# A change to a kernel

A Trainium2 kernel in raw Bass. Each change is traced through the code before it is run; then its result is given, and at the end why.

## The inputs

From the reference program:

~~~python
kernel_name = 'mk_metaformer_d1_conv_nhwc256_r4_3808c6'
~~~

The reference program's inputs, by name, type and shape:

~~~text
x: float32 [4, 32, 32, 64]
L0_conv_ln_g: float32 [64]
L0_conv_ln_b: float32 [64]
L0_conv_in_proj_w: float32 [256, 64]
L0_conv_conv_w: float32 [128, 4]
L0_conv_conv_b: float32 [128]
L0_conv_x_proj_w: float32 [36, 128]
L0_conv_dt_proj_w: float32 [128, 4]
L0_conv_dt_proj_b: float32 [128]
L0_conv_A_log: float32 [128, 16]
L0_conv_D: float32 [128]
L0_conv_out_proj_w: float32 [64, 128]
L0_conv_proj_w: float32 [64, 64]
L0_conv_proj_b: float32 [64]
L0_conv_skip_scale: float32 [1]
L0_ffn_gate_w: float32 [64, 8]
L0_ffn_gate_b: float32 [8]
L0_ffn_w1: float32 [8, 64, 256]
L0_ffn_b1: float32 [8, 256]
L0_ffn_w2: float32 [8, 256, 64]
L0_ffn_b2: float32 [8, 64]
~~~

## The kernel

This version passes the check below. Parts that the changes do not touch are left out, as marked.

~~~python
from contextlib import ExitStack
import concourse.bass as bass
from concourse import mybir
ALU = mybir.AluOpType
ACT = mybir.ActivationFunctionType
AX = mybir.AxisListType.X
F32 = mybir.dt.float32
BF16 = mybir.dt.bfloat16
I32 = mybir.dt.int32
P = 128
B, H, W, C = 4, 32, 32, 64
L = H * W
T = L // P
DI = 2 * C
N = 16
R = 4
TAPS = 4
HALF = 512
E, F = 8, 256
CAP = (B * L * 5 // 4 + E - 1) // E
ET = CAP // P
LN_C_EPS, LN_EPS = 1e-6, 1e-5
R_ONE, R_RES, R_PRB, R_ID, ROW = C, C + 1, 2 * C + 1, 2 * C + 2, 2 * C + 3
NOWHERE = 1 << 20
SENT = 16 * T
BC_ALONE = 16
CSLOTS = 4
class Chain:
    def __init__(self, eng, sem, turn, steps):
        self.eng, self.sem, self.base, self.steps, self.n = eng, sem, turn * steps, steps, 0
    def __call__(self, ins):
        self.n += 1
        assert self.n <= self.steps
        ins.then_inc(self.sem, 1)
        self.eng.wait_ge(self.sem, self.base + self.n)
    def end(self):
        assert self.n == self.steps, (self.n, self.steps)
def metaformer_layer(nc, x, ln_g, ln_b, in_proj_w, conv_w, conv_b, x_proj_w, dt_proj_w, dt_proj_b, A_log,
                     D, out_proj_w, proj_w, proj_b, skip_scale, gate_w, gate_b, w1, b1, w2, b2, out):
    x_dram = x.rearrange("b h w c -> (b h w) c").rearrange("(b t p) c -> b p t c", b=B, p=P)
    out_rows = out.rearrange("b h w c -> (b h w) c")
    out_dram = out_rows.rearrange("(b t p) c -> b p t c", b=B, p=P)
    slots_dram = nc.dram_tensor("slots", (E * CAP, ROW), F32, kind="Internal").ap()
    c_rows = nc.dram_tensor("c_rows", (B, N, L), F32, kind="Internal").ap()
    with ExitStack() as ctx:
        def sb(name, shape, dt=F32):
            return ctx.enter_context(nc.sbuf_tensor(name, shape, dt))
        def sem(name):
            return ctx.enter_context(nc.semaphore(name))
        Bp = ctx.enter_context(nc.psum_tensor("Bp", [P, L], F32))
        Cp = ctx.enter_context(nc.psum_tensor("Cp", [P, L], F32))
        Yp = ctx.enter_context(nc.psum_tensor("Yp", [P, L], F32))
        M0 = ctx.enter_context(nc.psum_tensor("M0", [P, HALF], F32))
        M1 = ctx.enter_context(nc.psum_tensor("M1", [P, HALF], F32))
        ident = sb("ident", [P, P])
        sel = sb("sel", [P, N, P])
        tri = sb("tri", [P, P], BF16)
        ones = sb("ones", [P, P], BF16)
        revc = sb("revc", [P, T, E])
        revi = sb("revi", [P, T, E], I32)
        ids = sb("ids", [P, B, T], I32)
        resets = sb("resets", [P, E, T + 1])
# ... lines 63 to 101 left out
        PW = sb("PW", [C + 1, C])
# ... lines 103 to 105 left out
        delta = sb("delta", [P, L])
        du = sb("du", [P, 2, L])
        bcs = sb("bcs", [P, 2, L])
# ... lines 109 to 112 left out
        xnT = sb("xnT", [P, L + 3])
        small = sb("small", [P, L], mybir.dt.uint8)
        tabs = sb("tabs", [P, L])
        trel = sb("trel", [P, L])
        te = sb("te", [P, L])
        dA = sb("dA", [P, 3, L])
        bx = sb("bx", [P, 2, L])
        h = sb("h", [P, 3, L])
        prod = sb("prod", [P, 4, L])
        csb = sb("csb", [P, CSLOTS, L])
        yt = sb("yt", [P, L])
        yt_free = yt
        bs = sb("bs", [P, 28, T])
        y2 = sb("y2", [P, T, C])
        bxm = sb("bxm", [P, T, C])
        n2 = sb("n2", [P, T, C + 1])
        bT = sb("bT", [C + 1, L])
# ... lines 130 to 135 left out
        before = sb("before", [P, E, T + 1], BF16)
        chosen = sb("chosen", [P, T], I32)
        slot = sb("slot", [P, T], I32)
        fill = sb("fill", [P, ROW])
        def within(buf, start, *dims):
            size = 1
            for d in dims:
                size *= d
            flat = buf[:, :, :].rearrange("p a l -> p (a l)")[:, start:start + size]
            names = "abcd"[:len(dims)]
            if len(dims) == 1:
                return flat
            return flat.rearrange(f"p ({' '.join(names)}) -> p {' '.join(names)}",
                                  **{k: d for k, d in zip(names[1:], dims[1:])})
        wi = within(dA, 0, 2, C)
        taps = within(dA, L, TAPS, C)
        squares = within(prod, 0, B * T, C)
        rows4 = within(h, 0, 4, ET, ROW)
        rows3 = within(csb, 0, 3, ET, ROW)
        rows1 = within(bx, 0, 1, ET, ROW)
        xe = [rows4[:, i] for i in range(4)] + [rows3[:, i] for i in range(3)] + [rows1[:, 0]]
        xT = within(prod, 0, 2, CAP)
        h0 = within(prod, 2 * CAP, 2, CAP)
        h1 = within(prod, 4 * CAP, 2, CAP)
        ye = within(dA, 0, 4, ET, C)
        yo = within(dA, 4 * ET * C, 2, ET, C)
        fin = within(dA, 2 * L, ET, C).bitcast(I32)
        x_first, x_rest = sem("x_first"), sem("x_rest")
        w_first, w_in, late_in = sem("w_first"), sem("w_in"), sem("late_in")
        pool_const, pool_init = sem("pool_const"), sem("pool_init")
        sel_done, taps_done = sem("sel_done"), sem("taps_done")
        c_stored = sem("c_stored")
        c_in = [sem(f"c_in{i}") for i in range(CSLOTS)]
        conv_tr, conv_ev, w_fold, w_tr, w_ev, w_mm, w_ready, aneg_done, a_exp = map(
            sem, "conv_tr conv_ev w_fold w_tr w_ev w_mm w_ready aneg_done a_exp".split())
        n_sum, n_mean, n_xm, n_sq, n_var, n_rstd, n_z = map(sem, "n_sum n_mean n_xm n_sq n_var n_rstd n_z".split())
        (f_z, f_tr, f_top, f_mx, f_xcr, f_mz, f_zr, f_silu, f_gate, f_skx, f_bc, f_row, f_dt, f_am, f_abs, f_exp, f_one, f_ln, f_sq, f_less, f_high, f_pick, f_delta, f_du) = map(sem, (
             "f_z f_tr f_top f_mx f_xcr f_mz f_zr f_silu f_gate f_skx f_bc f_row "
             "f_dt f_am f_abs f_exp f_one f_ln f_sq f_less f_high f_pick f_delta f_du").split())
        s_B, s_mul, s_dA, s_scan, s_pP, s_sum = map(sem, "s_B s_mul s_dA s_scan s_pP s_sum".split())
        (b_yt, b_yg, b_op, b_y2, b_sum, b_xm, b_sq, b_var, b_n2, b_tr, b_n2T, b_pr, b_t1, b_sum3, b_sq3,
         b_var3, b_h3, b_tr3, b_h3T, b_gate, b_ld, b_ex, b_oh, b_pos, b_idx, b_pool, b_dve, b_dve2, b_dve3, b_res, b_sent, l_dve, l_var, l_rstd) = map(sem, (
             "b_yt b_yg b_op b_y2 b_sum b_xm b_sq b_var b_n2 b_tr b_n2T b_pr b_t1 b_sum3 b_sq3 "
             "b_var3 b_h3 b_tr3 b_h3T b_gate b_ld b_ex b_oh b_pos b_idx b_pool b_dve b_dve2 b_dve3 b_res b_sent l_dve l_var l_rstd").split())
        fill_done = sem("fill_done")
        e_in = [sem(f"e_in{e}") for e in range(E)]
        e_out = [sem(f"e_out{i}") for i in range(2)]
        e_zero, e_tr, e_xT, e_up, e_h0, e_h1, e_dn, e_y, e_yo, e_dve, e_diff = map(sem, (
            "e_zero e_tr e_xT e_up e_h0 e_h1 e_dn e_y e_yo e_dve e_diff").split())
        def at(buf, b):
            return buf[:, b % 2, :]
        def at_half(buf, b, q):
            return buf[:, b % 2, q * HALF:(q + 1) * HALF]
        def at_tiles(buf, b):
            return buf[:, bass.ds(b, 1), :, :].rearrange("p b t c -> p (b t) c")
        def over(col, n):
            return col.unsqueeze(2).broadcast_to([P, col.shape[1], n])
        def first(b):
            return isinstance(b, int) and b == 0
        def last(g):
            return isinstance(g, int) and g == B - 1
        def back_bank(g, stage, q=0):
            if last(g):
                return {"turn": (M1[:, :], M0[:, :])[q], "proj": Bp[:, 0:HALF], "gate": Cp[:, 0:HALF]}[stage]
            return M1[:, :]
        def tiles(psum, n, k=T):
            return psum.rearrange("p (t c) -> p t c", t=k)[:, :, 0:n]
        HB = [slice(0, HALF), slice(HALF, L)]
        def bank(f, stage, q):
            if stage == "rows" or stage == "norm":
                return {"norm": (M0, M1), "rows": (M1, M0 if first(f) else M1)}[stage][q][:, :]
            if not first(f):
                return (M1 if (stage, q) == ("conv", 0) else M0)[:, :]
            return {"conv": Yp, "gate": Cp, "step": Yp}[stage][:, HB[q]]
        def spread_bank(n):
            return (Bp, Cp)[n % 2][:, :]
        block = ctx.enter_context(nc.Block())
        @block.sync
        def _(sp):
            sp.dma_start(xs_in[:, 0], x_dram[0]).then_inc(x_first, 16)
            for dst, src in ((wi[:, :, :], in_proj_w.rearrange("(h p) c -> p h c", p=P)), (cw[:, :], conv_w),
                             (gcol[:, :], ln_g.unsqueeze(1)), (bcol[:, :], ln_b.unsqueeze(1)),
                             (cb[:, :], conv_b.unsqueeze(1))):
                sp.dma_start(dst, src).then_inc(w_first, 16)
            for dst, src in ((dtb[:, :], dt_proj_b.unsqueeze(1)),
                             (xbc[:, :], x_proj_w[R:R + 2 * N, :]), (xdt[:, :], x_proj_w[0:R, :]),
                             (dtw[:, :], dt_proj_w), (alog[:, :], A_log), (Dcol[:, :], D.unsqueeze(1)),
                             (wo[:, :], out_proj_w), (pw[:, :], proj_w), (pb[:, :], proj_b.unsqueeze(0)),
                             (skcol[:, :], skip_scale.unsqueeze(0).broadcast_to([P, 1])),
                             (gskip[:, :], ln_g.unsqueeze(0).broadcast_to([P, C])),
                             (bskip[:, :], ln_b.unsqueeze(0).broadcast_to([P, C])),
                             (b1r[:, :], b1.rearrange("e (h f) -> (e h) f", h=2))):
                sp.dma_start(dst, src).then_inc(w_in, 16)
            sp.dma_start(xs_in[:, 1:B], x_dram[1:B].rearrange("b p t c -> p b t c")).then_inc(x_rest, 16)
            for dst, src in ((gw[0:C, :], gate_w), (gw[C:C + 1, :], gate_b.unsqueeze(0)),
                             (w1s[0:C, :, :], w1.rearrange("e c f -> c e f")),
                             (w2s[:, :, :, :], w2.rearrange("e (h f) c -> f e h c", h=2)),
                             (b2s[:, :, :], b2.unsqueeze(0).broadcast_to([P, E, C]))):
                sp.dma_start(dst, src).then_inc(late_in, 16)
            def store_rows(s):
                sp.wait_ge(f_row, 2 * s + 2)
                sp.dma_start(c_rows[s], bcs[N:2 * N, s % 2, :]).then_inc(c_stored, 16)
            store_rows(0)
            for s in range(B):
                sp.wait_ge(c_stored, 16 * (s + 1))
                for n in range(N):
                    k = N * s + n
                    if k >= CSLOTS:
                        sp.wait_ge(s_pP, k - CSLOTS + 1)
                    sp.dma_start(csb[:, k % CSLOTS, :], c_rows[s, n:n + 1, :].broadcast_to([P, L])
                                 ).then_inc(c_in[k % CSLOTS], 16)
                    if n == 13 and s + 1 < B:
                        store_rows(s + 1)
            sp.wait_ge(b_sent, 16 + SENT * B)
            for e in range(E):
                sp.dma_start(xe[e], slots_dram[e * CAP:(e + 1) * CAP, :].rearrange("(k p) r -> p k r", p=P)
                             ).then_inc(e_in[e], 16)
        @block.gpsimd
        def _(pool):
            po = nc.gpsimd
            po.memset(ident[:, :], 0.0).then_inc(pool_init, 1)
            po.memset(tri[:, :], 1.0).then_inc(pool_init, 1)
            po.memset(ones[:, :], 1.0)
# ... lines 259 to 287 left out
            po.dma_start(slots_dram.rearrange("(k p) r -> p k r", p=P),
                         fill[:, :].unsqueeze(1).broadcast_to([P, E * ET, ROW])).then_inc(b_sent, 16)
            def rstd(link, s, var_sum, o):
                link(po.tensor_tensor(s[:, o, :], s[:, var_sum, :], invC[:, 0:T], ALU.mult))
                link(po.tensor_tensor(s[:, o + 1, :], s[:, o, :], eps5[:, :], ALU.add))
                link(po.tensor_tensor(s[:, o + 2, :], s[:, o + 1, :], mhalf[:, 0:T], ALU.pow))
# ... lines 294 to 307 left out
            def scan(s, n):
                k = N * s + n
                pool.wait_ge(c_in[k % CSLOTS], 16 * (k // CSLOTS + 1))
                pool.wait_ge(s_scan, k + 1)
                if k >= 4:
                    pool.wait_ge(s_sum, k - 3)
                po.tensor_tensor(prod[:, k % 4, :], h[:, k % 3, :], csb[:, k % CSLOTS, :], ALU.mult).then_inc(s_pP, 1)
            def front(f, n):
                if n == 2:
                    if first(f):
                        pool.wait_ge(f_z, 1)
                        pool.wait_ge(w_fold, 1)
                    po.tensor_tensor(at_tiles(fz, f), at_tiles(fz, f), gskip[:, :].unsqueeze(1).broadcast_to([P, T, C]),
                                     ALU.mult)
                    pool.drain()
                    po.tensor_tensor(at_tiles(skx, f), at_tiles(fz, f), bskip[:, :].unsqueeze(1).broadcast_to([P, T, C]),
                                     ALU.add).then_inc(f_skx, 1)
                if n == 13:
                    pool.wait_ge(f_ln, f + 1)
                    po.tensor_tensor(tabs[:, :], yt_free[:, :], tabs[:, :], ALU.subtract).then_inc(f_less, 1)
                    po.tensor_tensor(trel[:, :], trel[:, :], at(du, f), ALU.add).then_inc(f_high, 1)
            def back(g, n):
                if last(g) and n in (4, 9):
                    k = n // 9
                    pool.wait_ge(l_var, k + 1)
                    po.tensor_tensor(bs[:, 10 * k + 5, :], bs[:, 10 * k + 4, :], mhalf[:, 0:T],
                                     ALU.pow).then_inc(l_rstd, 1)
                if not last(g) and n in (3, 8):
                    k = 0 if n == 3 else 1
                    pool.wait_ge((b_sum, b_sum3)[k], g + 1)
                    o = 10 * k
                    link = Chain(pool, b_pool, 2 * g + k, 4)
                    link(po.tensor_tensor(bs[:, o + 1, :], bs[:, o, :], invC[:, 0:T], ALU.mult))
                    src = (y2[:, :, :], rows[:, :, R_RES:R_RES + C])[k]
                    po.tensor_tensor(bxm[:, :, :], src, over(bs[:, o + 1, :], C), ALU.subtract).then_inc(b_xm, 1)
                    pool.wait_ge(b_xm, 2 * g + k + 1)
                    po.tensor_tensor((n2, rows)[k][:, :, 0:C], bxm[:, :, :], bxm[:, :, :],
                                     ALU.mult).then_inc((b_sq, b_sq3)[k], 1)
                    links[k] = link
                if not last(g) and n in (4, 9):
                    k = 0 if n == 4 else 1
                    o = 10 * k
                    pool.wait_ge((b_var, b_var3)[k], g + 1)
                    link = links[k]
                    rstd(link, bs, o + 2, o + 3)
                    link.end()
                    dst = (n2[:, :, 0:C], rows[:, :, 0:C])[k]
                    po.tensor_tensor(dst, bxm[:, :, :], over(bs[:, o + 5, :], C),
                                     ALU.mult).then_inc((b_n2, b_h3)[k], 1)
                if n == 16:
                    pool.wait_ge(b_idx, g + 1)
                    po.tensor_tensor(slot[:, :], chosen[:, :], zero[:, :], ALU.add)
                    pool.drain()
                    for t in range(T):
                        po.indirect_dma_start(slots_dram[:, :], bass.IndirectOffsetOnAxis(ap=slot[:, t:t + 1], axis=0),
                                              rows[:, t, :], None, bounds_check=last_slot,
                                              oob_is_err=False).then_inc(b_sent, 16)
                    po.dma_start(out_dram[bass.ds(g, 1)].rearrange("b p t c -> p (b t) c"),
                                 rows[:, :, R_RES:R_RES + C]).then_inc(b_res, 16)
# ... lines 367 to 371 left out
            def step(s, has_front, has_back):
                for n in range(16):
                    if has_back:
                        back(s - 1, n)
                    if has_front:
                        front(s + 1, n)
                    scan(s, n)
                if has_back:
                    back(s - 1, 16)
# ... lines 381 to 396 left out
        def _(act):
            ac = nc.scalar
            def act_set():
                ac.preload_act_table_set("natural_log_exp_and_others")
            def front(f, n):
# ... lines 402 to 425 left out
                else:
# ... lines 427 to 438 left out
                    if n == 7:
                        act.drain()
                        ac.activation(at(u, f), at(u, f), ACT.Silu).then_inc(f_silu, 1)
                        ac.activation(at(sz, f), at(sz, f), ACT.Silu).then_inc(f_gate, 1)
                        act_set()
                for q in range(2):
                    if n == (BC_ALONE if first(f) else 9 + q):
                        act.wait_ge(f_bc, 2 * f + q + 1)
                        if f >= 2 and q == 0:
                            act.wait_ge(c_stored, 16 * (f - 1))
                        ac.activation(bcs[:, f % 2, HB[q]], bank(f, "rows", q), ACT.Copy).then_inc(f_row, 1)
                if first(f) and n in (10, 11):
                    act.wait_ge(f_dt, n - 9)
                    ac.activation(tabs[:, HB[n - 10]], bank(f, "step", n - 10), ACT.Abs,
                                  bias=dtb[:, :]).then_inc(f_abs, 1)
                if first(f) and n == 11:
                    act.drain()
                    ac.activation(at(du, f), tabs[:, :], ACT.Exp, scale=-1.0).then_inc(f_exp, 1)
                if first(f) and n == 12:
                    act.wait_ge(f_one, 1)
                    ac.activation(tabs[:, :], bx[:, 0, :], ACT.Ln).then_inc(f_ln, 1)
                    ac.activation(te[:, :], at(du, f), ACT.Square, scale=0.5 ** 0.5).then_inc(f_sq, 1)
                if not first(f) and n in (10, 11):
                    q = n - 10
                    act.wait_ge(f_dt, 2 * f + q + 1)
                    ac.activation(tabs[:, HB[q]], bank(f, "step", q), ACT.Abs, bias=dtb[:, :])
                    ac.activation(trel[:, HB[q]], bank(f, "step", q), ACT.Relu, bias=dtb[:, :]).then_inc(f_am, 1)
                if not first(f) and n == 11:
                    act.drain()
                    if f >= 2:
                        act.wait_ge(s_mul, 16 * (f - 1))
                    ac.activation(at(du, f), tabs[:, :], ACT.Exp, scale=-1.0)
                    act.drain()
                    ac.activation(yt_free[:, :], at(du, f), ACT.Copy, bias=1.0)
                if not first(f) and n == 12:
                    act.drain()
                    ac.activation(tabs[:, :], yt_free[:, :], ACT.Ln)
                    ac.activation(yt_free[:, :], yt_free[:, :], ACT.Copy, bias=-1.0).then_inc(f_ln, 1)
                    ac.activation(te[:, :], at(du, f), ACT.Square, scale=0.5 ** 0.5).then_inc(f_sq, 1)
            def decay(s, n):
                if n >= 3:
                    act.wait_ge(s_scan, 16 * s + n - 2)
                elif not first(s):
                    act.wait_ge(s_scan, 16 * s - (15 - n) % 3)
                ac.activation(dA[:, n % 3, :], delta[:, :], ACT.Exp, scale=aneg[:, n:n + 1]).then_inc(s_dA, 1)
            def scan(s, n):
                if n + 2 < 16:
                    decay(s, n + 2)
            def back(g, n):
                if n in (5, 6, 10, 11):
                    k, q = n // 10, (n - 5) % 5
                    act.wait_ge((b_tr, b_tr3)[k], 2 * g + q + 1)
                    ac.activation(bT[:, HB[q]], back_bank(g, "turn", q)[0:C + 1], ACT.Copy).then_inc((b_n2T, b_h3T)[k], 1)
                if n == 14:
                    act.wait_ge(b_ld, g + 1)
                    ac.activation(lex[:, :, :], ld[:, :, :], ACT.Exp).then_inc(b_ex, 1)
            ac.preload_act_table(ACT.Silu)
            def input_norm(k, b0, b1):
                act.wait_ge(n_xm, k + 1)
                ac.activation(squares[:, b0 * T:b1 * T, :], fz[:, b0:b1].rearrange("p b t c -> p (b t) c"),
                              ACT.Square).then_inc(n_sq, 1)
# ... lines 500 to 507 left out
            act.wait_ge(aneg_done, 1)
            def step(s, has_front, has_back):
                act.wait_ge(f_delta, s + 1)
                decay(s, 0)
                decay(s, 1)
                for n in range(16):
                    scan(s, n)
                    if has_back and n < 10:
                        back(s - 1, n)
                    if has_front:
                        front(s + 1, n)
                    if has_back and n >= 10:
                        back(s - 1, n)
# ... lines 521 to 526 left out
            def channels(e):
                act.wait_ge(e_tr, e + 1)
                if e >= 2:
                    act.wait_ge(e_up, 2 * (e - 1))
                ac.activation(xT[0:C, e % 2, :], Bp[0:C, 0:CAP], ACT.Copy).then_inc(e_xT, 1)
# ... lines 532 to 543 left out
        def _(pe):
            te_ = nc.tensor
            idn = ident[:, :]
            def conv_weights():
                pe.wait_ge(w_first, 16 * 5)
                pe.wait_ge(pool_const, 1)
                te_.transpose(Cp[0:C, 256:384], wi[:, 1, :], idn)
                pe.wait_ge(taps_done, 1)
                te_.transpose(Cp[:, 0:128], taps[:, 0:2, :].rearrange("p k c -> p (k c)"), idn)
                te_.transpose(Cp[:, 128:256], taps[:, 2:4, :].rearrange("p k c -> p (k c)"), idn).then_inc(conv_tr, 1)
            def other_weights():
                te_.transpose(Bp[:, 384:416], xbc[:, :], ident[0:2 * N, 0:2 * N])
                te_.transpose(Bp[0:R, 512:640], dtw[:, :], idn)
                te_.transpose(Bp[:, 640:704], wo[:, :], ident[0:C, 0:C])
                te_.transpose(Bp[0:C, 704:768], pw[:, :], ident[0:C, 0:C])
                te_.transpose(Bp[:, 768:784], b1r[:, :], ident[0:2 * E, 0:2 * E]).then_inc(w_tr, 1)
            def weight_products():
                pe.wait_ge(w_ev, 1)
                te_.matmul(Bp[:, 0:P], xdt[:, :], dtwT[:, :], start=True, stop=True)
                te_.matmul(Bp[0:C + 1, 784:784 + C], gfold[:, :], pwT[:, :], start=True, stop=False)
                te_.matmul(Bp[0:C + 1, 784:784 + C], last1[:, :], pb[:, :], start=False, stop=True).then_inc(w_mm, 1)
                pe.wait_ge(w_ready, 1)
            def front(f, n):
                if n == 0:
                    pe.wait_ge(f_z, f + 1)
                    pe.wait_ge(f_row, 2 * f)
                    if f >= 2:
                        pe.wait_ge(f_am, 2 * f - 2)
                    for q in range(2):
                        for t in range(4):
                            ins = te_.transpose(bank(f, "norm", q)[0:C + 1, t * P:(t + 1) * P], zt[:, 4 * q + t, :],
                                                idn)
                        ins.then_inc(f_tr, 1)
                if n in (2, 3):
                    q = n - 2
                    pe.wait_ge(f_top, 2 * f + q + 1)
                    if q == 1 and not (isinstance(f, int) and f <= 1):
                        pe.wait_ge(b_y2, f - 1)
                    if first(f):
                        pe.wait_ge(conv_ev, 1)
                    dst = bank(f, "conv", q)
                    te_.matmul(dst, tapA[:, :], xnT[:, q * HALF:(q + 1) * HALF], start=True, stop=False)
                    te_.matmul(dst, tapB[:, :], xnT[:, 2 + q * HALF:2 + (q + 1) * HALF], start=False,
                               stop=True).then_inc(f_mx, 1)
                if n in (4, 5):
                    q = n - 4
                    if not first(f):
                        pe.wait_ge((f_xcr, f_zr)[q], 2 * f - q)
                    te_.matmul(bank(f, "gate", q), wzT[:, :], xnT[0:C, 3 + q * HALF:3 + (q + 1) * HALF], start=True,
                               stop=True).then_inc(f_mz, 1)
                if n in (8, 9) and not (first(f) and n == 9):
                    for q in ((0, 1) if first(f) else (n - 8,)):
                        if q == 0:
                            pe.wait_ge(f_silu, f + 1)
                            if f >= 2:
                                pe.wait_ge(b_t1, f - 1)
                        elif not first(f):
                            pe.wait_ge(f_row, 2 * f + 1)
                        te_.matmul(bank(f, "rows", q), bcT[:, :, :].rearrange("p k r -> p (k r)"), at_half(u, f, q),
                                   start=True, stop=True).then_inc(f_bc, 1)
                if n in (9, 10):
                    q = n - 9
                    if first(f):
                        pe.wait_ge(f_silu, f + 1)
                    else:
                        if q == 0:
                            pe.wait_ge(f_zr, 2 * f)
                        else:
                            pe.wait_ge(f_am, 2 * f - 1)
                    te_.matmul(bank(f, "step", q), wdt[:, :], at_half(u, f, q), start=True, stop=True).then_inc(f_dt, 1)
            def spread(s, n):
                if s or n >= 2:
                    pe.wait_ge(s_scan, 16 * s + n - 1)
                for q in range(2):
                    ins = te_.matmul(spread_bank(n)[:, HB[q]], sel[:, n, :], bcs[:, s % 2, HB[q]], start=True, stop=True)
                ins.then_inc(s_B, 1)
            def add_state(s, n):
                pe.wait_ge(s_pP, 16 * s + n + 1)
                if n == 0 and not first(s):
                    pe.wait_ge(b_yt, s)
                for q in range(2):
                    ins = te_.matmul(Yp[:, HB[q]], idn, prod[:, (16 * s + n) % 4, HB[q]], start=(n == 0),
                                     stop=(n == 15), skip_group_check=True)
                ins.then_inc(s_sum, 1)
            def back(g, n):
                if n == 1:
                    pe.wait_ge(b_yg, g + 1)
                    for t in range(T):
                        ins = te_.matmul(M0[:, t * C:(t + 1) * C], yt[:, t * P:(t + 1) * P], woT[:, :], start=True,
                                         stop=True)
                    ins.then_inc(b_op, 1)
                if n in (4, 5, 10, 11):
                    k, q = n // 10, (n - 4) % 6
                    if q == 0:
                        pe.wait_ge((b_n2, b_h3)[k], g + 1)
                        pe.wait_ge((b_y2, b_t1)[k], g + 1)
                    else:
                        if not last(g):
                            pe.wait_ge((b_n2T, b_h3T)[k], 2 * g + 1)
                    src = (n2, rows)[k]
                    for t in range(4):
                        ins = te_.transpose(back_bank(g, "turn", q)[0:C + 1, t * P:(t + 1) * P], src[:, 4 * q + t, 0:C + 1], idn)
                    ins.then_inc((b_tr, b_tr3)[k], 1)
                if n == 6:
                    for t in range(T):
                        if t == 0 and last(g):
                            pe.wait_ge(b_n2T, 2 * g + 1)
                        if t == (T // 2 if last(g) else 0):
                            pe.wait_ge(b_n2T, 2 * g + 2)
                        ins = te_.matmul(back_bank(g, "proj")[:, t * C:(t + 1) * C], bT[:, t * P:(t + 1) * P], PW[:, :], start=True,
                                         stop=True)
                    ins.then_inc(b_pr, 1)
                if n == 12:
                    pe.wait_ge(late_in, 16 * 5)
                    for t in range(T):
                        if t == 0 and last(g):
                            pe.wait_ge(b_h3T, 2 * g + 1)
                        if t == (T // 2 if last(g) else 0):
                            pe.wait_ge(b_h3T, 2 * g + 2)
                        ins = te_.matmul(back_bank(g, "gate")[:, t * E:(t + 1) * E], bT[:, t * P:(t + 1) * P], gw[:, :], start=True,
                                         stop=True)
                    ins.then_inc(b_gate, 1)
                if n == 14:
                    pe.wait_ge(b_oh, g + 1)
                    te_.matmul(M1[:, T * E:2 * T * E], tri[:, :], oh[:, :, 1:T + 1], start=True, stop=False,
                               skip_group_check=True)
                    te_.matmul(M1[:, T * E:2 * T * E], ones[:, :], before[:, :, 0:T], start=False, stop=True,
                               skip_group_check=True).then_inc(b_pos, 1)
            conv_weights()
            for n in range(7):
                front(0, n)
            pe.wait_ge(w_fold, 1)
            other_weights()
            weight_products()
            for n in (9, 10, 8):
                front(0, n)
            pe.wait_ge(sel_done, 1)
            def step(s, has_front, has_back):
                pe.wait_ge(f_row, 2 * s + 2)
                spread(s, 0)
                if has_back:
                    add_state(s - 1, 14)
                spread(s, 1)
                if has_back:
                    add_state(s - 1, 15)
                for n in range(16):
                    if has_front:
                        front(s + 1, n)
                    if has_front and n == 1:
                        pe.wait_ge(f_top, 2 * s + 4)
                    if has_front and n == 4:
                        pe.wait_ge(f_xcr, 2 * s + 1)
                    if has_front and n == 10:
                        pe.wait_ge(f_row, 2 * s + 4)
                    if has_back:
                        back(s - 1, n)
                    if n + 2 < 16:
                        spread(s, n + 2)
                    if 1 <= n < 15:
                        add_state(s, n - 1)
                if has_back:
                    back(s - 1, 16)
            step(0, True, False)
            for s in range(1, B - 1):
# ... lines 708 to 713 left out
            def turn(e):
                pe.wait_ge(e_in[e], 16)
                if e:
                    pe.wait_ge(e_xT, e)
                for k in range(ET):
                    ins = te_.transpose(Bp[0:C, k * P:(k + 1) * P], xe[e][:, k, 0:C], idn)
                ins.then_inc(e_tr, 1)
            def up(e):
                pe.wait_ge(e_xT, e + 1)
                for k, dst in enumerate((Cp, Yp)):
                    if e:
                        pe.wait_ge((e_h0, e_h1)[k], e)
                    for c in (slice(0, HALF), slice(HALF, CAP)):
                        ins = te_.matmul(dst[:, c], w1s[:, e, k * P:(k + 1) * P], xT[:, e % 2, c], start=True,
                                         stop=True)
                    ins.then_inc(e_up, 1)
            def down(e):
                pe.wait_ge(e_h0, e + 1)
                pe.wait_ge(e_h1, e + 1)
                if e >= 2:
                    pe.wait_ge(e_y, e - 1)
                for k in range(ET):
                    for i, hid in enumerate((h0, h1)):
                        ins = te_.matmul((M0, M1)[e % 2][:, k * C:(k + 1) * C], hid[:, e % 2, k * P:(k + 1) * P],
                                         w2s[:, e, i, :], start=(i == 0), stop=(i == 1))
                ins.then_inc(e_dn, 1)
# ... lines 740 to 755 left out
        def _(dve):
            ve = nc.vector
            X = mybir.AxisListType.X
            def input_sum(k, c):
                dve.wait_ge((x_first, x_rest)[k], 16)
                ve.reduce_sum(fs[:, 0, c], xs_in[:, :, :, :].rearrange("p b t c -> p (b t) c")[:, c, :],
                              X).then_inc(n_sum, 1)
            def input_squares(k, c):
                dve.wait_ge(n_sq, k + 1)
                ve.reduce_sum(fs[:, 2, c], squares[:, c, :], X).then_inc(n_var, 1)
            def normed_tiles(f):
                dve.wait_ge(n_z, 1 if first(f) else 2)
                ve.tensor_copy(zt[:, :, 0:C], at_tiles(fz, f)).then_inc(f_z, 1)
            def front(f, n):
                if n == 14:
                    if first(f):
                        dve.wait_ge(f_ln, 1)
                        ve.tensor_tensor(tabs[:, :], bx[:, 1, :], tabs[:, :], ALU.subtract).then_inc(f_less, 1)
                    dve.wait_ge(f_less, f + 1)
                    dve.wait_ge(f_sq, f + 1)
                    ve.tensor_scalar(small[:, :], at(du, f), 2.0 ** -10, None, ALU.is_lt)
                    dve.drain()
                    ve.copy_predicated(tabs[:, :], small[:, :], te[:, :]).then_inc(f_pick, 1)
                if n == 15:
                    dve.wait_ge(f_pick, f + 1)
                    dve.wait_ge(f_high, f + 1)
                    if not first(f):
                        dve.wait_ge(s_dA, 16 * f)
                    ve.tensor_tensor(delta[:, :], trel[:, :], tabs[:, :], ALU.subtract).then_inc(f_delta, 1)
                    dve.wait_ge(f_delta, f + 1)
                    ve.tensor_tensor(at(du, f), delta[:, :], at(u, f), ALU.mult).then_inc(f_du, 1)
            def drive(s, n):
                dve.wait_ge(s_B, 16 * s + n + 1)
                ve.tensor_tensor(spread_bank(n), spread_bank(n), at(du, s), ALU.mult).then_inc(s_mul, 1)
            def scan(s, n):
                k = N * s + n
                if k >= 3:
                    dve.wait_ge(s_pP, k - 2)
                dve.wait_ge(s_mul, k + 1)
                dve.wait_ge(s_dA, k + 1)
                ve.tensor_tensor_scan(h[:, k % 3, :], dA[:, n % 3, :], spread_bank(n), 0.0, ALU.mult,
                                      ALU.add).then_inc(s_scan, 1)
                if n + 1 < 16:
                    drive(s, n + 1)
            def last_norm(k, src, dst, done):
                link, o = Chain(dve, l_dve, k, 4), 10 * k
                link(ve.tensor_scalar(bs[:, o + 1, :], bs[:, o, :], 1.0 / C, None, ALU.mult))
                link(ve.tensor_tensor(bxm[:, :, :], src, over(bs[:, o + 1, :], C), ALU.subtract))
                link(ve.tensor_tensor(dst, bxm[:, :, :], bxm[:, :, :], ALU.mult))
                link(ve.reduce_sum(bs[:, o + 2, :], dst, X))
                link.end()
                ve.tensor_scalar(bs[:, o + 4, :], bs[:, o + 2, :], 1.0 / C, LN_EPS, ALU.mult, ALU.add).then_inc(l_var, 1)
                dve.wait_ge(l_rstd, k + 1)
                ve.tensor_tensor(dst, bxm[:, :, :], over(bs[:, o + 5, :], C), ALU.mult).then_inc(done, 1)
            def back(g, n):
                if n == 0:
                    dve.wait_ge(s_sum, 16 * g + 16)
                    ve.scalar_tensor_tensor(yt[:, :], at(u, g), Dcol[:, :], Yp[:, :], ALU.mult,
                                            ALU.add).then_inc(b_yt, 1)
                    dve.wait_ge(b_yt, g + 1)
                    dve.wait_ge(f_gate, g + 1)
                    ve.tensor_tensor(yt[:, :], yt[:, :], at(sz, g), ALU.mult).then_inc(b_yg, 1)
                if n == 2:
                    dve.wait_ge(b_op, g + 1)
                    dve.wait_ge(f_skx, g + 1)
                    ve.tensor_tensor(y2[:, :, :], tiles(M0[:, :], C), at_tiles(skx, g), ALU.add).then_inc(b_y2, 1)
                    dve.wait_ge(b_y2, g + 1)
                    ve.reduce_sum(bs[:, 0, :], y2[:, :, :], X).then_inc(b_sum, 1)
# ... lines 824 to 830 left out
                if n == 7:
# ... lines 832 to 835 left out
                    t1 = rows[:, :, R_RES:R_RES + C]
                    ve.tensor_tensor(t1, tiles(back_bank(g, "proj"), C), at_tiles(xs_in, g), ALU.add).then_inc(b_t1, 1)
                    dve.wait_ge(b_t1, g + 1)
                    ve.reduce_sum(bs[:, 10, :], t1, X).then_inc(b_sum3, 1)
# ... lines 840 to 842 left out
                if n == 13:
# ... lines 844 to 856 left out
                    ve.tensor_tensor_scan(before[:, :, :].rearrange("p e t -> p (e t)"),
                                          resets[:, :, :].rearrange("p e t -> p (e t)"),
                                          oh[:, :, :].rearrange("p e t -> p (e t)"), 0.0, ALU.mult,
                                          ALU.add).then_inc(b_oh, 1)
                    dve.wait_ge(b_oh, g + 1)
                    link(ve.tensor_copy(oh[:, :, 0:1], before[:, :, T:T + 1]))
                    link.end()
                if n == 15:
# ... lines 865 to 878 left out
                    link.end()
                    ve.tensor_tensor(chosen[:, :], bs[:, 26, :], bs[:, 25, :], ALU.add).then_inc(b_idx, 1)
            one, rest_of_x = slice(0, T), slice(T, B * T)
            ve.memset(w1s[C:P, :, :], 0.0)
            input_sum(0, one)
            dve.wait_ge(w_first, 16 * 5)
            for k in range(TAPS):
                ins = ve.tensor_scalar(taps[:, k, :], wi[:, 0, :], cw[:, k:k + 1], None, ALU.mult)
            ins.then_inc(taps_done, 1)
            input_squares(0, one)
            dve.wait_ge(conv_tr, 1)
# ... lines 890 to 897 left out
            ve.tensor_scalar(gskip[:, :], gskip[:, :], skcol[:, :], None, ALU.mult)
            ve.tensor_scalar(bskip[:, :], bskip[:, :], skcol[:, :], None, ALU.mult).then_inc(w_fold, 1)
            input_sum(1, rest_of_x)
            dve.wait_ge(w_tr, 1)
            for dst, src in ((bcT[:, :, :], Bp[:, 384:416].unsqueeze(1).broadcast_to([P, 4, 2 * N])), (dtwT[:, :], Bp[0:R, 512:640]), (woT[:, :], Bp[:, 640:704]),
                             (pwT[:, :], Bp[0:C, 704:768]), (b1c[:, :], Bp[:, 768:784])):
                ins = ve.tensor_copy(dst, src)
            ins.then_inc(w_ev, 1)
            dve.wait_ge(w_mm, 1)
            ve.tensor_copy(wdt[:, :], Bp[:, 0:P])
            ve.tensor_copy(PW[:, :], Bp[0:C + 1, 784:784 + C]).then_inc(w_ready, 1)
            ve.tensor_copy(sel[:, :, :], ident[:, 0:N].unsqueeze(2).broadcast_to([P, N, P])).then_inc(sel_done, 1)
            dve.wait_ge(a_exp, 1)
            ve.tensor_scalar(aneg[:, :], aneg[:, :], -1.0, None, ALU.mult).then_inc(aneg_done, 1)
            for q in range(2):
                dve.wait_ge(f_abs, q + 1)
                ve.tensor_scalar(trel[:, HB[q]], bank(0, "step", q), dtb[:, :], 0.0, ALU.add, ALU.max)
            input_squares(1, rest_of_x)
            dve.wait_ge(f_exp, 1)
            ve.tensor_scalar(bx[:, 0, :], at(du, 0), 1.0, None, ALU.add).then_inc(f_one, 1)
            dve.wait_ge(f_one, 1)
            ve.tensor_scalar(bx[:, 1, :], bx[:, 0, :], -1.0, None, ALU.add)
            ve.tensor_tensor(trel[:, :], trel[:, :], at(du, 0), ALU.add).then_inc(f_high, 1)
            dve.wait_ge(f_high, 1)
            for n in (14, 15):
                front(0, n)
            def step(s, has_front, has_back):
                dve.wait_ge(f_du, s + 1)
                drive(s, 0)
                if has_front:
                    normed_tiles(s + 1)
                for n in range(16):
                    scan(s, n)
                    if has_back:
                        back(s - 1, n)
                    if has_front:
                        front(s + 1, n)
                if has_back:
                    back(s - 1, 16)
# ... lines 937 to 944 left out
            for e in range(E):
# ... lines 946 to 948 left out
                ve.tensor_tensor(y, tiles((M0, M1)[e % 2][:, 0:ET * C], C, ET),
                                 b2s[:, e, :].unsqueeze(1).broadcast_to([P, ET, C]), ALU.add).then_inc(e_y, 1)
                dve.wait_ge(e_y, e + 1)
                link(ve.tensor_tensor(y, y, xe[e][:, :, R_PRB:R_PRB + 1].broadcast_to([P, ET, C]), ALU.mult))
                ve.tensor_tensor(diff, y, y, ALU.subtract).then_inc(e_diff, 1)
                ve.tensor_scalar(cl, y, 1e4, -1e4, ALU.min, ALU.max)
                link(ve.tensor_tensor(ok, y, y, ALU.is_equal))
# ... lines 956 to 959 left out
                if e >= 2:
                    dve.wait_ge(e_out[e % 2], 16 * ET * (e // 2))
                ve.tensor_tensor(yo[:, e % 2], cl, xe[e][:, :, R_RES:R_RES + C], ALU.add).then_inc(e_yo, 1)
                link.end()
_INS = ['x', 'L0_conv_ln_g', 'L0_conv_ln_b', 'L0_conv_in_proj_w', 'L0_conv_conv_w', 'L0_conv_conv_b',
# ... lines 965 to 967 left out
_OUTS = [((4, 32, 32, 64), 'float32')]
def kernel(**inputs):
# ... lines 970 to 975 left out
    for name in _INS:
        a = _np.ascontiguousarray(inputs[name])
        arrays[f"in_{name}_dram"] = a
        args.append(nc.dram_tensor(f"in_{name}_dram", a.shape, _mybir.dt.from_np(a.dtype), kind="ExternalInput").ap())
    for i, (shape, dtype) in enumerate(_OUTS):
        dt = _mybir.dt.from_np(_np.dtype(dtype))
        args.append(nc.dram_tensor(f"out_{i}_dram", shape, dt, kind="ExternalOutput").ap())
# ... lines 983 to 987 left out
~~~

## The check

Each version is built for the chip and then run in the instruction-level simulator with its race detector on. The run must end, and the outputs must be finite and agree with the reference within bounds. A version can fail by a data race, a semaphore race, a deadlock, NaN or inf, wrong values, a read of memory that it has not written, or a refusal by the build. The simulator fills memory that was never written with NaN and refuses most reads of bytes that still belong to an earlier tile. The race detector takes semaphore waits and drains, with what follows from them, as order. Queue order serves between TensorE's matmuls and transposes, except in the row-tile case below; on another engine it does not order a compute instruction's write after an earlier compute instruction's read, whatever the distance. It also counts as data races, when nothing orders them, two engines on one PSUM bank and 32-partition quadrant, reads included; two matmuls from different row tiles of one tiling mode into one bank and quadrant; and two Pool instructions in which different Q7 cores both read or both write the same 16 partitions, the cores being counted from each operand's start partition. A wait on an engine's compute instruction covers its earlier compute instructions. Most reads of SBUF or PSUM bytes last written under another tensor's name are refused, padding included.

## Change 1, to the kernel above

~~~diff
--- before.py
+++ after.py
@@ -41,7 +41,7 @@
     out_rows = out.rearrange("b h w c -> (b h w) c")
     out_dram = out_rows.rearrange("(b t p) c -> b p t c", b=B, p=P)
     slots_dram = nc.dram_tensor("slots", (E * CAP, ROW), F32, kind="Internal").ap()
-    c_rows = nc.dram_tensor("c_rows", (B, N, L), F32, kind="Internal").ap()
+    bc_rows = nc.dram_tensor("bc_rows", (B, 2 * N, L), F32, kind="Internal").ap()
     with ExitStack() as ctx:
         def sb(name, shape, dt=F32):
             return ctx.enter_context(nc.sbuf_tensor(name, shape, dt))
@@ -53,7 +53,6 @@
         M0 = ctx.enter_context(nc.psum_tensor("M0", [P, HALF], F32))
         M1 = ctx.enter_context(nc.psum_tensor("M1", [P, HALF], F32))
         ident = sb("ident", [P, P])
-        sel = sb("sel", [P, N, P])
         tri = sb("tri", [P, P], BF16)
         ones = sb("ones", [P, P], BF16)
         revc = sb("revc", [P, T, E])
@@ -116,10 +115,10 @@
         trel = sb("trel", [P, L])
         te = sb("te", [P, L])
         dA = sb("dA", [P, 3, L])
-        bx = sb("bx", [P, 2, L])
         h = sb("h", [P, 3, L])
         prod = sb("prod", [P, 4, L])
         csb = sb("csb", [P, CSLOTS, L])
+        bsb = sb("bsb", [P, CSLOTS, L])
         yt = sb("yt", [P, L])
         yt_free = yt
         bs = sb("bs", [P, 28, T])
@@ -152,7 +151,7 @@
         squares = within(prod, 0, B * T, C)
         rows4 = within(h, 0, 4, ET, ROW)
         rows3 = within(csb, 0, 3, ET, ROW)
-        rows1 = within(bx, 0, 1, ET, ROW)
+        rows1 = within(bsb, 0, 1, ET, ROW)
         xe = [rows4[:, i] for i in range(4)] + [rows3[:, i] for i in range(3)] + [rows1[:, 0]]
         xT = within(prod, 0, 2, CAP)
         h0 = within(prod, 2 * CAP, 2, CAP)
@@ -163,8 +162,9 @@
         x_first, x_rest = sem("x_first"), sem("x_rest")
         w_first, w_in, late_in = sem("w_first"), sem("w_in"), sem("late_in")
         pool_const, pool_init = sem("pool_const"), sem("pool_init")
-        sel_done, taps_done = sem("sel_done"), sem("taps_done")
-        c_stored = sem("c_stored")
+        taps_done = sem("taps_done")
+        bc_stored = sem("bc_stored")
+        b_in = [sem(f"b_in{i}") for i in range(CSLOTS)]
         c_in = [sem(f"c_in{i}") for i in range(CSLOTS)]
         conv_tr, conv_ev, w_fold, w_tr, w_ev, w_mm, w_ready, aneg_done, a_exp = map(
             sem, "conv_tr conv_ev w_fold w_tr w_ev w_mm w_ready aneg_done a_exp".split())
@@ -172,7 +172,7 @@
         (f_z, f_tr, f_top, f_mx, f_xcr, f_mz, f_zr, f_silu, f_gate, f_skx, f_bc, f_row, f_dt, f_am, f_abs, f_exp, f_one, f_ln, f_sq, f_less, f_high, f_pick, f_delta, f_du) = map(sem, (
              "f_z f_tr f_top f_mx f_xcr f_mz f_zr f_silu f_gate f_skx f_bc f_row "
              "f_dt f_am f_abs f_exp f_one f_ln f_sq f_less f_high f_pick f_delta f_du").split())
-        s_B, s_mul, s_dA, s_scan, s_pP, s_sum = map(sem, "s_B s_mul s_dA s_scan s_pP s_sum".split())
+        s_mul, s_dA, s_scan, s_pP, s_sum = map(sem, "s_mul s_dA s_scan s_pP s_sum".split())
         (b_yt, b_yg, b_op, b_y2, b_sum, b_xm, b_sq, b_var, b_n2, b_tr, b_n2T, b_pr, b_t1, b_sum3, b_sq3,
          b_var3, b_h3, b_tr3, b_h3T, b_gate, b_ld, b_ex, b_oh, b_pos, b_idx, b_pool, b_dve, b_dve2, b_dve3, b_res, b_sent, l_dve, l_var, l_rstd) = map(sem, (
              "b_yt b_yg b_op b_y2 b_sum b_xm b_sq b_var b_n2 b_tr b_n2T b_pr b_t1 b_sum3 b_sq3 "
@@ -207,8 +207,6 @@
             if not first(f):
                 return (M1 if (stage, q) == ("conv", 0) else M0)[:, :]
             return {"conv": Yp, "gate": Cp, "step": Yp}[stage][:, HB[q]]
-        def spread_bank(n):
-            return (Bp, Cp)[n % 2][:, :]
         block = ctx.enter_context(nc.Block())
         @block.sync
         def _(sp):
@@ -234,17 +232,29 @@
                 sp.dma_start(dst, src).then_inc(late_in, 16)
             def store_rows(s):
                 sp.wait_ge(f_row, 2 * s + 2)
-                sp.dma_start(c_rows[s], bcs[N:2 * N, s % 2, :]).then_inc(c_stored, 16)
+                sp.dma_start(bc_rows[s], bcs[0:2 * N, s % 2, :]).then_inc(bc_stored, 16)
+            def bring_B(s, n):
+                k = N * s + n
+                if k >= CSLOTS:
+                    sp.wait_ge(s_mul, k - CSLOTS + 1)
+                sp.dma_start(bsb[:, k % CSLOTS, :], bc_rows[s, n:n + 1, :].broadcast_to([P, L])
+                             ).then_inc(b_in[k % CSLOTS], 16)
+            def bring_C(s, n):
+                k = N * s + n
+                if k >= CSLOTS:
+                    sp.wait_ge(s_pP, k - CSLOTS + 1)
+                sp.dma_start(csb[:, k % CSLOTS, :], bc_rows[s, N + n:N + n + 1, :].broadcast_to([P, L])
+                             ).then_inc(c_in[k % CSLOTS], 16)
             store_rows(0)
             for s in range(B):
-                sp.wait_ge(c_stored, 16 * (s + 1))
+                sp.wait_ge(bc_stored, 16 * (s + 1))
+                bring_B(s, 0)
+                bring_B(s, 1)
                 for n in range(N):
-                    k = N * s + n
-                    if k >= CSLOTS:
-                        sp.wait_ge(s_pP, k - CSLOTS + 1)
-                    sp.dma_start(csb[:, k % CSLOTS, :], c_rows[s, n:n + 1, :].broadcast_to([P, L])
-                                 ).then_inc(c_in[k % CSLOTS], 16)
-                    if n == 13 and s + 1 < B:
+                    bring_C(s, n)
+                    if n + 2 < N:
+                        bring_B(s, n + 2)
+                    if n == 12 and s + 1 < B:
                         store_rows(s + 1)
             sp.wait_ge(b_sent, 16 + SENT * B)
             for e in range(E):
@@ -445,7 +455,7 @@
                     if n == (BC_ALONE if first(f) else 9 + q):
                         act.wait_ge(f_bc, 2 * f + q + 1)
                         if f >= 2 and q == 0:
-                            act.wait_ge(c_stored, 16 * (f - 1))
+                            act.wait_ge(bc_stored, 16 * (f - 1))
                         ac.activation(bcs[:, f % 2, HB[q]], bank(f, "rows", q), ACT.Copy).then_inc(f_row, 1)
                 if first(f) and n in (10, 11):
                     act.wait_ge(f_dt, n - 9)
@@ -456,7 +466,7 @@
                     ac.activation(at(du, f), tabs[:, :], ACT.Exp, scale=-1.0).then_inc(f_exp, 1)
                 if first(f) and n == 12:
                     act.wait_ge(f_one, 1)
-                    ac.activation(tabs[:, :], bx[:, 0, :], ACT.Ln).then_inc(f_ln, 1)
+                    ac.activation(tabs[:, :], h[:, 0, :], ACT.Ln).then_inc(f_ln, 1)
                     ac.activation(te[:, :], at(du, f), ACT.Square, scale=0.5 ** 0.5).then_inc(f_sq, 1)
                 if not first(f) and n in (10, 11):
                     q = n - 10
@@ -611,12 +621,6 @@
                         else:
                             pe.wait_ge(f_am, 2 * f - 1)
                     te_.matmul(bank(f, "step", q), wdt[:, :], at_half(u, f, q), start=True, stop=True).then_inc(f_dt, 1)
-            def spread(s, n):
-                if s or n >= 2:
-                    pe.wait_ge(s_scan, 16 * s + n - 1)
-                for q in range(2):
-                    ins = te_.matmul(spread_bank(n)[:, HB[q]], sel[:, n, :], bcs[:, s % 2, HB[q]], start=True, stop=True)
-                ins.then_inc(s_B, 1)
             def add_state(s, n):
                 pe.wait_ge(s_pP, 16 * s + n + 1)
                 if n == 0 and not first(s):
@@ -677,14 +681,10 @@
             weight_products()
             for n in (9, 10, 8):
                 front(0, n)
-            pe.wait_ge(sel_done, 1)
             def step(s, has_front, has_back):
                 pe.wait_ge(f_row, 2 * s + 2)
-                spread(s, 0)
                 if has_back:
                     add_state(s - 1, 14)
-                spread(s, 1)
-                if has_back:
                     add_state(s - 1, 15)
                 for n in range(16):
                     if has_front:
@@ -697,8 +697,6 @@
                         pe.wait_ge(f_row, 2 * s + 4)
                     if has_back:
                         back(s - 1, n)
-                    if n + 2 < 16:
-                        spread(s, n + 2)
                     if 1 <= n < 15:
                         add_state(s, n - 1)
                 if has_back:
@@ -770,7 +768,7 @@
                 if n == 14:
                     if first(f):
                         dve.wait_ge(f_ln, 1)
-                        ve.tensor_tensor(tabs[:, :], bx[:, 1, :], tabs[:, :], ALU.subtract).then_inc(f_less, 1)
+                        ve.tensor_tensor(tabs[:, :], h[:, 1, :], tabs[:, :], ALU.subtract).then_inc(f_less, 1)
                     dve.wait_ge(f_less, f + 1)
                     dve.wait_ge(f_sq, f + 1)
                     ve.tensor_scalar(small[:, :], at(du, f), 2.0 ** -10, None, ALU.is_lt)
@@ -783,17 +781,20 @@
                         dve.wait_ge(s_dA, 16 * f)
                     ve.tensor_tensor(delta[:, :], trel[:, :], tabs[:, :], ALU.subtract).then_inc(f_delta, 1)
                     dve.wait_ge(f_delta, f + 1)
-                    ve.tensor_tensor(at(du, f), delta[:, :], at(u, f), ALU.mult).then_inc(f_du, 1)
+                    ve.tensor_tensor(Cp[:, :], delta[:, :], at(u, f), ALU.mult).then_inc(f_du, 1)
             def drive(s, n):
-                dve.wait_ge(s_B, 16 * s + n + 1)
-                ve.tensor_tensor(spread_bank(n), spread_bank(n), at(du, s), ALU.mult).then_inc(s_mul, 1)
+                k = N * s + n
+                if k:
+                    dve.wait_ge(s_scan, k)
+                dve.wait_ge(b_in[k % CSLOTS], 16 * (k // CSLOTS + 1))
+                ve.tensor_tensor(Bp[:, :], Cp[:, :], bsb[:, k % CSLOTS, :], ALU.mult).then_inc(s_mul, 1)
             def scan(s, n):
                 k = N * s + n
                 if k >= 3:
                     dve.wait_ge(s_pP, k - 2)
                 dve.wait_ge(s_mul, k + 1)
                 dve.wait_ge(s_dA, k + 1)
-                ve.tensor_tensor_scan(h[:, k % 3, :], dA[:, n % 3, :], spread_bank(n), 0.0, ALU.mult,
+                ve.tensor_tensor_scan(h[:, k % 3, :], dA[:, n % 3, :], Bp[:, :], 0.0, ALU.mult,
                                       ALU.add).then_inc(s_scan, 1)
                 if n + 1 < 16:
                     drive(s, n + 1)
@@ -906,7 +907,6 @@
             dve.wait_ge(w_mm, 1)
             ve.tensor_copy(wdt[:, :], Bp[:, 0:P])
             ve.tensor_copy(PW[:, :], Bp[0:C + 1, 784:784 + C]).then_inc(w_ready, 1)
-            ve.tensor_copy(sel[:, :, :], ident[:, 0:N].unsqueeze(2).broadcast_to([P, N, P])).then_inc(sel_done, 1)
             dve.wait_ge(a_exp, 1)
             ve.tensor_scalar(aneg[:, :], aneg[:, :], -1.0, None, ALU.mult).then_inc(aneg_done, 1)
             for q in range(2):
@@ -914,9 +914,9 @@
                 ve.tensor_scalar(trel[:, HB[q]], bank(0, "step", q), dtb[:, :], 0.0, ALU.add, ALU.max)
             input_squares(1, rest_of_x)
             dve.wait_ge(f_exp, 1)
-            ve.tensor_scalar(bx[:, 0, :], at(du, 0), 1.0, None, ALU.add).then_inc(f_one, 1)
+            ve.tensor_scalar(h[:, 0, :], at(du, 0), 1.0, None, ALU.add).then_inc(f_one, 1)
             dve.wait_ge(f_one, 1)
-            ve.tensor_scalar(bx[:, 1, :], bx[:, 0, :], -1.0, None, ALU.add)
+            ve.tensor_scalar(h[:, 1, :], h[:, 0, :], -1.0, None, ALU.add)
             ve.tensor_tensor(trel[:, :], trel[:, :], at(du, 0), ALU.add).then_inc(f_high, 1)
             dve.wait_ge(f_high, 1)
             for n in (14, 15):
~~~

### Trace

1. The hunks in order.
 - DRAM `c_rows` (B,N,L) becomes `bc_rows` (B,2N,L).
 - `sel` goes.
 - `bx` goes and `bsb` [P,4,L] comes.
 - `rows1` moves from `bx` to `bsb`.
 - Semaphores: `sel_done`, `c_stored` and `s_B` go; `bc_stored` and `b_in[0..3]` come.
 - `spread_bank` goes.
 - SP stores 2N rows, gains `bring_B`/`bring_C`, and moves the next store from n==13 to n==12.
 - ACT's wait on the store is renamed, and its first `Ln` reads `h[:,0]`.
 - PE loses `spread`, its `s_scan` waits and the `sel_done` wait.
 - DVE: the f=0 temporaries move to `h[:,0:2]`, du*u goes to `Cp`, `drive` writes `Bp` from `Cp` and `bsb`, and `scan` reads `Bp`; the copy that built `sel` goes.

2. Space. `sel` was 16*128*4 = 8192 bytes per partition and `bx` 2*1024*4 = 8192; `bsb` is 4*1024*4 = 16384. The net is 0 bytes. PSUM tensors are unchanged at 8 banks. Named semaphores rise by two, from 116 printed to 118, below the 256 on the core, of which some are reserved. `rows1` needs ET*ROW = 5*131 = 655 floats of 4096.

3. Operand legality. `drive` reads `Cp` (PSUM) and `bsb` (SBUF) and writes fp32 `Bp`. `scan` reads SBUF `dA` and PSUM `Bp`. The Trainium skill's PSUM page allows VectorE one PSUM tensor input and 4-byte writes; both hold. `f_du` reads two SBUF tensors, all starting at partition 0.

4. Values. The old `sel[:, n, :]` broadcast `ident[:, n]`, so the matmul copied row n of `bcs` to every partition. `bring_B` reads `bc_rows[s, n]`, stored from `bcs[0:2 * N]`, the same row. `bring_C` reads row N+n, formerly row n of a store that began at N. Both agree.

5. Are B's slots reused safely? For k=0..3 there is no wait and `bsb` is fresh. At k=4, `sp.wait_ge(s_mul, 1)` means drive 0 finished reading slot 0. At k=32 (s=2, n=0) the wait is s_mul>=29, drive 28's read of slot 0. At k=63, s_mul>=60, drive 59 on slot 3. The reader waits for `16 * (k // CSLOTS + 1)`: 16 at k=0, 144 at k=32, 256 at k=63. Each slot has its own semaphore, and a refill follows a drive that waited for the full count, so two DMAs never share a count in flight.

6. DRAM order and `bcs` reuse. SP waits for `bc_stored` 16(s+1) before reading `bc_rows[s]`; store s+1 is issued only after that wait, so one store is in flight. ACT at f=2 rewrites `bcs[:,0]` after bc_stored>=16, store 0; at f=3 after 32, store 1. PE no longer reads `bcs`, so the store is its only reader and it is covered.

7. Can the store at n==12 deadlock? At s=1, SP has by then issued C through n=12 and B through n=14, then waits for f_row>=6, the second `bcs` copy of front(2,10). ACT reaches it after decay(1,12), which needs s_scan>=26, that is scan(1,9). That needs B through 9 and, through `s_pP`, C through 6. PE's front(2,9) needs `f_silu` (ACT n=7), `b_t1` (DVE back(0,7)) and the first copy. Pool's n=8 and DVE's n=9 lie within the rows already brought. At the boundary, bring_B(2,0) waits for s_mul>=29, drive(1,12), whose row is in. Inside a step, bring_B(s,14) needs drive(s,10), with B 10 already issued and C through 12. No cycle forms.

8. `Bp` is now a single buffer. Does drive k overwrite what scan k-1 reads? `if k: dve.wait_ge(s_scan, k)` means scan k-1 completed: s_scan>=1 for k=1, >=16 for k=16, >=63 for k=63. Scan waits for s_mul>=k+1 for its read. For k=0, earlier DVE reads of `Bp` precede the DVE instruction behind `dve.wait_ge(f_delta, 1)`, a wait that covers them; PE's writes there were awaited by `w_mm`.

9. `Cp`. front(s+1,15) writes it after scan(s,15), which waited for s_mul>=16s+16, so the last `drive` has read it. The next `step` waits for `f_du`. For f=0, the gate matmul used `Cp`; its evacuation is left out in part. If ACT does it, DVE's `f_ln` wait covers it; if DVE does, the `f_delta` wait does. For g=3, PE writes `Bp` and `Cp` only behind `b_n2T` and `b_h3T`, which follow DVE's last scan through `b_n2` and `b_h3`. Between these points the printed lines put no other engine on these four banks.

10. `h` as a temporary. DVE writes `h[:,0]` with `f_one`, and ACT reads after f_one>=1. DVE writes `h[:,1]`, then waits for `f_high` from a later DVE instruction, which covers it before the subtract. scan(0,0) overwrites slot 0 after DVE waited for `f_ln`; scan(0,1) overwrites slot 1 after f_less>=1. All bytes keep the name `h`.

11. `du` now keeps exp(-|x|). Its readers are ACT `Square`, Pool's add and DVE `is_lt`. ACT at f=2 rewrites slot 0 after s_mul>=16, which follows DVE's waits on `f_sq` and `f_high` and its own read. The `drive` operand no longer comes from `du`.

12. What did `s_B` order as a side effect? It told DVE how far PE was. `zt`: normed_tiles(s+1) rewrites tiles that PE's front(s,0) read; DVE waited for `f_ln` in front(s,14), and ACT had waited for `f_dt`, later than those transposes. `yt`: the next write comes after `b_op`. `oh` and `rows` are rewritten after `b_gate` or `b_pos`; those lines in back are partly left out, but the writers lie a step later, behind DVE's `f_ln` wait.

13. What did PE's `s_scan` waits order? add_state(0,0) overwrites `Yp`, read at f=0 by ACT and DVE: `s_pP` follows `s_scan`, which follows those reads. front(s+1,0) overwrites M0/M1 after f_z>=s+2, which follows DVE's back(s-2,15). In step 3, with no front, back(2,1) writes M0 after `b_yg`; DVE had waited for `f_ln` of f=3, after ACT's M0 reads. ACT's rewrite of `u` and `sz` rests on ACT's own `decay` waits: at n=2, s_scan>=16s+2, after back(s-1,0).

14. Expert stage. SP writes xe[7] into `bsb` after `b_sent`, which follows `b_idx`, hence every drive and every `b_in` wait. No reader of slot 0 remains.

15. Weighing. No fault appeared on the printed lines. The riskiest access is `drive` overwriting the single `Bp` that the previous scan reads, closed by `dve.wait_ge(s_scan, k)`; the `Cp` rewrite is closed by scan's `s_mul` wait. Residual doubt lies in the left-out evacuation lines. A pass is forecast.

Verdict before the run: it passes the check (chance of passing: 86 in 100).

### Result

The version passed the check. It also gave the right result on a Trainium2 chip.

## Why change 1 passed

A near version failed with a data race:

~~~text
RaceCondition: Single-core race (core 0)
WRITE(Bp) without proper synchronization with prior op READ(Bp) which is DVE instruction #38, but this WRITE is only synchronized with DVE instructions through #36.
Prior Instruction I-2185 : DVE TensorScalarPtr wait:S[s_dA]>=1 out=[dt.float32@h_set:[[3072, 128], [1, 1024]]] in=[dt.float32@dA_set:[[3072, 128], [1, 1024]], 0, dt.float32@Bp_set:[[1024, 128], [1, 1024]]] op0=AluOpType.mult reverse0=False op1=AluOpType.add reverse1=False apply_transpose=False is_tensor_scalar_addr=False is_scalar_tensor_tensor=True is_tensor_tensor_scan=True negate_second_output=False  update:S[s_scan]++1
[cut]
~~~

From that version to this one:

~~~diff
--- before.py
+++ after.py
@@ -785,4 +785,6 @@
             def drive(s, n):
                 k = N * s + n
+                if k:
+                    dve.wait_ge(s_scan, k)
                 dve.wait_ge(b_in[k % CSLOTS], 16 * (k // CSLOTS + 1))
                 ve.tensor_tensor(Bp[:, :], Cp[:, :], bsb[:, k % CSLOTS, :], ALU.mult).then_inc(s_mul, 1)
~~~

The easiest place to break was the single `Bp`. The old code alternated `Bp` and `Cp` through `spread_bank`, and PE's `pe.wait_ge(s_scan, 16 * s + n - 1)` held each refill until the scan of that bank had finished; DVE then followed through `s_B`. Change 1 removes both. Now `drive(s, n + 1)` is issued right after the scan that reads `Bp`, and rewrites the same bytes. `if k:` with `dve.wait_ge(s_scan, k)` keeps it right: drive k starts only after scan k-1 has completed.

The near version differs only by lacking those two lines. Its message names a write of `Bp` not ordered behind a read by DVE instruction #38, I-2185, which waits `s_dA` >= 1, writes `h` and reads `dA` and `Bp`, all at offset 0: scan(0,0). The writer is not named; it is likely drive(0,1).

The deciding rule is stated by the check and shown by the message: on DVE, queue order does not order a write after an earlier read. The Trainium skill measures stale read-after-write on that engine. The near version was not run on a chip.

The trace in hindsight. Step 8 decided it: it named the single buffer, quoted the wait and counted `s_scan` 1, 16 and 63, and the near version's race confirms that the line is needed.

Steps 12 and 13 contain false support. Step 12 says "DVE waited for `f_ln` in front(s,14)", and step 13 "DVE had waited for `f_ln` of f=3". That wait stands under `if first(f)`, so it runs for f=0 only. For f=1 to 3 the cover is `dve.wait_ge(f_sq, f + 1)`, whose ACT instruction follows the `f_dt` waits; both conclusions stand. Step 12's last clause, which puts the writers of `oh` and `rows` "behind DVE's `f_ln` wait", is false too, and `f_sq` does not mend it for `oh`, since PE's read of it in `back` at n == 14 follows both its last `f_dt` matmul of the step and the `b_tr3` transposes that ACT waits for; the printed cover for both is `dve.wait_ge(s_sum, 16 * g + 16)` in back(g,0). Step 11's list of the readers of `du` is short: ACT's `Copy` with `bias=1.0` reads it for f=1 to 3, and DVE reads it twice more at f=0; the same waits cover these reads.

Steps 9 and 12 leaned on left-out evacuation and `back` lines; the pass settles them for the checker's run.

To carry over. When a change folds two alternating buffers into one and removes another engine's refill, check that a wait or an explicit drain orders the new VectorE writer after the previous reader, even when both are on the same queue.
